# A change to a kernel

A Trainium2 kernel in raw Bass. Each change is traced through the code before it is run; then its result is given, and at the end why.

## The inputs

From the reference program:

~~~python
kernel_name = 'mk_xattn_ffn_d1_seqx_r4_502e00'
~~~

The reference program's inputs, by name, type and shape:

~~~text
x: float32 [2, 1024, 256]
ctx_1024: float32 [2, 154, 256]
mask_BxSxS2_bk0: bool [2, 1024, 154]
L0_xattn_W_attn: float32 [256, 512]
L0_ffn_gate_w: float32 [8, 256]
L0_ffn_w1: float32 [8, 256, 256]
L0_ffn_b1: float32 [8, 256]
L0_ffn_w2: float32 [8, 256, 256]
L0_ffn_b2: float32 [8, 256]
L0_ffn_w3: float32 [8, 256, 256]
L0_ffn_b3: float32 [8, 256]
L0_ffn_sw1: float32 [512, 256]
L0_ffn_sw2: float32 [512, 256]
L0_ffn_sw3: float32 [256, 512]
~~~

## The kernel

This version passes the check below. Parts that the changes do not touch are left out, as marked.

~~~python
from contextlib import ExitStack
import concourse.bass as bass
from concourse import mybir
F32 = mybir.dt.float32
F32R = mybir.dt.float32r
BF16 = mybir.dt.bfloat16
I32 = mybir.dt.int32
U8 = mybir.dt.uint8
ALU = mybir.AluOpType
ACT = mybir.ActivationFunctionType
X = mybir.AxisListType.X
P = 128
B, S, D = 2, 1024, 256
KEYS = 154
T = B * S
NT = T // P
TB = NT // B
DC = D // P
NE, TOP = 8, 2
H = 256
FI = 512
REGION = T + P
FILLER = NE * REGION
ROW = D + 4
NCONST = 17
MAXT = (T * TOP + NE * (P - 1)) // P
SKIP = 1 << 20
EPS = 1e-5
NEG = -3.0e38
def bass_xattn_moe(nc, x, enc_t, mask, w_ctx, w_dec, gate_t, sw12, sw3, w13, w2, bias, out):
    ctx = ExitStack()
    with ctx:
        def sb(name, shape, dt=F32):
            return ctx.enter_context(nc.sbuf_tensor(name, shape, dt))
        def bank(name):
            return ctx.enter_context(nc.psum_tensor(name, [P, 512], F32))
        def sem(name):
            return ctx.enter_context(nc.semaphore(name))
        sorted_rows = nc.dram_tensor("sorted_rows", [FILLER + P, ROW], F32, kind="Internal").ap()
        expert_out = nc.dram_tensor("expert_out", [TOP * T, D], F32, kind="Internal").ap()
        x_all = sb("x_all", [P, NT, D])
        w13_hi = sb("w13_hi", [P, NE, DC, 2 * H], F32R)
        w13_lo = sb("w13_lo", [P, NE, DC, 2 * H], F32R)
        w2_hi = sb("w2_hi", [P, NE, DC, D], F32R)
        w2_lo = sb("w2_lo", [P, NE, DC, D], F32R)
# ... lines 46 to 55 left out
        def att(t, e):
            return t[:, e, :, :].rearrange("p c n -> p (c n)")
# ... lines 58 to 66 left out
        nhalf = sb("nhalf", [P, 1])
        desc = sb("desc", [P, 2, NE])
        dest_i = sb("dest_i", [P, NT, TOP], I32)
        fill_blk = sb("fill_blk", [P, ROW])
        next_row = sb("next_row", [P, NE])
        base_row = sb("base_row", [1, NE])
        m128 = sb("m128", [1, NE, NT])
        upto = sb("upto", [1, NE, NE])
        st6 = sb("st6", [P, 2, 6])
        mv = sb("mv", [P, 2, 2])
        ve = sb("ve", [P, 2])
        rstd = sb("rstd", [P, 2])
        xn = sb("xn", [P, 2, D])
        xT_hi = sb("xT_hi", [P, DC, P], F32R)
        xT_lo = sb("xT_lo", [P, DC, P], F32R)
# ... lines 82 to 88 left out
        xn2 = sb("xn2", [P, 4, D])
# ... lines 90 to 96 left out
        logit = sb("logit", [P, 2, NE])
        rmax = sb("rmax", [P, 2])
        ex = sb("ex", [P, 2, NE])
        rsum = sb("rsum", [P, 2])
        rrcp = sb("rrcp", [P, 2])
        score = sb("score", [P, 2, NE])
        cand = sb("cand", [P, 2, NE])
        first = sb("first", [P, 2])
        hot = sb("hot", [P, TOP, 2, NE])
        wgt = sb("wgt", [P, TOP, 2])
        rest = sb("rest", [P, 2, NE])
        member = sb("member", [P, 2, NE], BF16)
# ... lines 109 to 111 left out
        rows = sb("rows", [P, 4, ROW])
# ... lines 113 to 146 left out
        psYe = [psO, psS]
        s_const = sem("constants_made")
        s_gh = sem("gate_hi")
        s_x = [sem("x_pair0"), sem("x_rest")]
        s_mask = sem("mask_loaded")
        s_gate = sem("gate_loaded")
        s_bias = sem("bias_loaded")
        s_ld = [sem("stage0_loaded"), sem("stage1_loaded")]
# ... lines 155 to 157 left out
        s_ehi = sem("expert_w_hi")
        s_elo = sem("expert_w_lo")
# ... lines 160 to 164 left out
        s_bn1, s_mv1, s_ve1, s_rs1, s_xn = sem("ln1_stats"), sem("ln1_mv"), sem("ln1_ve"), sem("ln1_rstd"), sem("xn_ready")
        s_bn2, s_mv2, s_ve2, s_rs2, s_xn2 = sem("ln2_stats"), sem("ln2_mv"), sem("ln2_ve"), sem("ln2_rstd"), sem("xn2_ready")
        s_t1, s_xh, s_xl = sem("xT_psum"), sem("xT_hi_ready"), sem("xT_lo_ready")
# ... lines 168 to 171 left out
        s_gl, s_lg = sem("gate_logits"), sem("logits_copied")
# ... lines 173 to 176 left out
        s_rt = sem("route_step")
        s_lc = sem("route_shifted")
        s_re = sem("route_exp")
        s_mem = sem("members_ready")
        s_rk = sem("ranks")
        s_rr = sem("ranks_read")
        s_wr = sem("weights_ready")
        s_pos = sem("pos_ready")
        s_row = sem("rows_scaled")
        s_sc = [sem(f"rows_scattered{k}") for k in range(4)]
        s_tb = sem("table_step")
        s_tab = sem("table_ready")
        s_fill = sem("filler_written")
# ... lines 190 to 199 left out
        s_pv, s_pp, s_pg = sem("passed_dve"), sem("passed_pe"), sem("passed_pool")
        block = ctx.enter_context(nc.Block())
        def apart(engine, passed):
            engine.sem_inc(passed, 1)
        def past(i, n):
            return not isinstance(i, int) or i >= n
        NSET = 5
        wctx_hi = hT_hi[:, :, :].rearrange("p a b -> p (a b)").rearrange("p (c n) -> p c n", c=DC)
        wctx_lo = hT_lo[:, :, :].rearrange("p a b -> p (a b)").rearrange("p (c n) -> p c n", c=DC)
        def setup_parts(n):
            raw = stage[:, n % 2, :]
            if n == 0:
                r = raw[:, 0:B * DC * KEYS].rearrange("p (b c k) -> p b c k", b=B, c=DC)
                return [(r[:, b], encT_hi[:, b, :, 0:KEYS], encT_lo[:, b, :, 0:KEYS]) for b in range(B)]
            if n == 1:
                return [(raw[:, 0:512].rearrange("p (c n) -> p c n", c=DC), wctx_hi, wctx_lo),
                        (raw[:, 512:1024].rearrange("p (c n) -> p c n", c=DC), wdec_hi, wdec_lo)]
            if n < 4:
                return [(raw, sw12_hi[:, n - 2, :], sw12_lo[:, n - 2, :])]
            return [(raw, sw3_hi[:, :, :].rearrange("p c n -> p (c n)"), sw3_lo[:, :, :].rearrange("p c n -> p (c n)"))]
        def w13_raw():
            return stage[:, 1, :]
        def w2_raw():
            return stage[:, 0, 0:DC * D]
        def flat(t, e):
            return t[:, bass.ds(e, 1), :, :].rearrange("p a c n -> p (a c n)")
        def comb(c):
            return bias_all[:, :, :].rearrange("p e n -> p (e n)").rearrange("p (k s t d) -> p k s t d", k=3, s=TOP, t=4)[:, c % 3]
# ... lines 228 to 240 left out
            def load_w13(e):
                sp.dma_start(w13_raw().rearrange("p (c n) -> p c n", c=DC), w13.rearrange("e (c p) n -> p e c n", p=P)[:, bass.ds(e, 1)].rearrange("p a c n -> p (a c) n")).then_inc(s_ld[1], 16)
            def load_w2(e):
                sp.dma_start(w2_raw().rearrange("p (c n) -> p c n", c=DC), w2.rearrange("e (c p) n -> p e c n", p=P)[:, bass.ds(e, 1)].rearrange("p a c n -> p (a c) n")).then_inc(s_ld[0], 16)
# ... lines 245 to 273 left out
            def load_rows(j, k, reuse):
                if reuse is not None:
                    sp.wait_ge(s_ix, reuse)
                r = sp.value_load(trow_i[0:1, bass.ds(j, 1)], min_val=0, max_val=FILLER)
                sp.dma_start(rin[:, k, :], sorted_rows[bass.ds(r, P), :]).then_inc(s_rin[k], 16)
# ... lines 279 to 289 left out
            def load_comb(c):
                for s in range(TOP):
                    sp.dma_start(comb(c)[:, s], yv[:, s, c // 2, (c % 2) * 4:(c % 2) * 4 + 4, :]).then_inc(s_c[c % 3], 16)
# ... lines 293 to 303 left out
            def three(o, lh, ll, rh, rl, start, stop):
                pe.matmul(o, lh, rh, start=start, stop=False)
                pe.matmul(o, lh, rl, start=False, stop=False)
                return pe.matmul(o, ll, rh, start=False, stop=stop)
# ... lines 308 to 388 left out
            def ranks(n):
                pe.wait_ge(s_mem, n)
                m0, m1 = member[:, 0, :], member[:, 1, :]
                pe.matmul(psPT[:, 256:264], earlier[:], m0, start=True, stop=True)
                pe.matmul(psPT[:, 264:272], earlier[:], m1, start=True, stop=False)
                pe.matmul(psPT[:, 264:272], ones[:], m0, start=False, stop=True)
                pe.matmul(psPT[:, 272:280], ones[:], m0, start=True, stop=False)
                pe.matmul(psPT[:, 272:280], ones[:], m1, start=False, stop=True).then_inc(s_rk, 1)
# ... lines 397 to 456 left out
        def _(act):
            xv = x.rearrange("b (p t) d -> p b t d", t=TB)
            act.dma_start(gate_raw[:], gate_t.rearrange("(c p) e -> p c e", p=P)).then_inc(s_gate, 16)
            act.dma_start(mask_sb[:, :, :].rearrange("p (b t) k -> p b (t k)", b=B), mask.rearrange("b (p t) k -> p b (t k)", t=TB)).then_inc(s_mask, 16)
            act.dma_start(x_all[:, 2:TB, :], xv[:, 0, 2:TB, :]).then_inc(s_x[1], 16)
            act.dma_start(x_all[:, TB:NT, :], xv[:, 1]).then_inc(s_x[1], 16)
            for n in range(NSET):
                act.wait_ge(s_ld[n % 2], [16, 32, 32, 48, 48][n])
                for raw, hi, _ in setup_parts(n):
                    mm = act.activation(hi, raw, ACT.Copy)
                mm.then_inc(s_shi, 1)
                if n == 1:
                    for b in range(B):
                        act.wait_ge(s_ew, b + 1)
                        act.activation(encW_hi[:, b].rearrange("p c n -> p (c n)"), [psG, psU][b][:, :], ACT.Copy).then_inc(s_ewh, 1)
            def evac(done, t, out, ps, ready):
                act.wait_ge(done, t)
                act.activation(out, ps, ACT.Copy).then_inc(ready, 1)
            def step(i, u, pair, attn=True, mid=True, tail=True):
                if attn:
                    evac(s_t1, i + 1, xT_hi[:, :, :], psX[:, 0:D].rearrange("p (c n) -> p c n", c=DC), s_xh)
                if tail:
                    evac(s_ht, i - 1, hT_hi[:, :, :], psHT[:, :].rearrange("p (c n) -> p c n", c=4), s_hh)
                if attn:
                    act.wait_ge(s_nm, i + 1)
                    if past(i, 2):
                        act.wait_ge(s_tp, i - 1)
                    act.activation(probs[:, u % 2, 0:KEYS], smk[:], ACT.Exp, bias=negmax[:, 0:1],
                                   accum_out=psum_p[:, u % 2:u % 2 + 1]).then_inc(s_ex, 1)
                if mid:
                    evac(s_t2, i, x2T_hi[:, :, :], psX2[:, 0:D].rearrange("p (c n) -> p c n", c=DC), s_x2h)
                    act.wait_ge(s_g, i)
                    if past(i, 2):
                        act.wait_ge(s_gs, i - 1)
                    act.activation(tanh_g[:], psG[:, :], ACT.Tanh, scale=0.5).then_inc(s_th, 1)
                if attn:
                    evac(s_tp, i + 1, pT_hi[:, :, :], psPT[:, 0:256].rearrange("p (c n) -> p c n", c=2), s_ph)
                if mid and u % 2 == 0:
                    act.wait_ge(s_lc, pair)
                    act.activation(ex[:, :, :], ex[:, :, :], ACT.Exp).then_inc(s_re, 1)
            step(0, 0, 0, mid=False, tail=False)
            step(1, 1, 0, tail=False)
            step(2, 2, 1)
            step(3, 3, 1)
            with act.Fori(1, NT // 4) as q:
                for u in range(4):
                    step(4 * q + u, u, 2 * q + u // 2)
            step(16, 0, 8, attn=False)
            step(17, 1, 8, attn=False, mid=False)
            act.wait_ge(s_o, NT)
            act.wait_ge(s_s, NT)
            for e in (6, 7):
                act.wait_ge(s_ld[1], 16 * (4 + e))
                act.activation(flat(w13_hi, e), w13_raw(), ACT.Copy).then_inc(s_lhi, 1)
                act.wait_ge(s_ld[0], 16 * (4 + e))
                act.activation(flat(w2_hi, e), w2_raw(), ACT.Copy).then_inc(s_lhi, 1)
            def estep(i, u, q, new=True, up=True, down=True):
                if new:
                    k = u % 2
# ... lines 516 to 536 left out
        def _(v):
            for t in (encT_hi, encT_lo):
                v.memset(t.bitcast(F32)[:, :, :, KEYS:256], 0.0).then_inc(s_pad, 1)
            v.memset(probs[:, :, KEYS:256], 0.0).then_inc(s_pad, 1)
            def ln_stats(src, k, bn, mvs, n):
                v.bn_stats(st6[:, k, :], src).then_inc(bn, 1)
                v.wait_ge(bn, n)
                if not isinstance(n, int):
                    apart(v, s_pv)
                v.bn_aggr(mv[:, k, :], st6[:, k, :]).then_inc(mvs, 1)
            def ln1_stats(t, n):
                ln_stats(xt(t), 0, s_bn1, s_mv1, n)
            def ln1_apply(t, k, n):
                v.wait_ge(s_rs1, n)
                if past(n, 3):
                    v.wait_ge(s_t1, n - 2)
                v.tensor_scalar(xn[:, k, :], xt(t), mv[:, 0, 0:1], rstd[:, 0:1], ALU.subtract, ALU.mult).then_inc(s_xn, 1)
            def xt(t):
                if isinstance(t, int):
                    return x_all[:, t, :]
                return x_all[:, bass.ds(t, 1), :].rearrange("p a d -> p (a d)")
            v.wait_ge(s_x[0], 16)
            ln1_stats(0, 1)
            for n in range(NSET):
                v.wait_ge(s_shi, n + 1)
                for raw, hi, lo in setup_parts(n):
                    mm = v.tensor_tensor(lo, raw, hi.bitcast(F32), ALU.subtract)
                mm.then_inc(s_slo, 1)
                if n == 0:
                    ln1_apply(0, 0, 1)
                if n == 1:
                    for b in range(B):
                        v.wait_ge(s_ewh, b + 1)
                        v.tensor_tensor(encW_lo[:, b].rearrange("p c n -> p (c n)"), [psG, psU][b][:, :],
                                        encW_hi[:, b].rearrange("p c n -> p (c n)").bitcast(F32), ALU.subtract).then_inc(s_ewl, 1)
            v.wait_ge(s_gate, 16)
            v.tensor_copy(gate_hi[:, :, :], gate_raw[:, :, :]).then_inc(s_gh, 1)
            v.wait_ge(s_gh, 1)
            v.tensor_tensor(gate_lo[:, :, :], gate_raw[:, :, :], gate_hi[:, :, :].bitcast(F32), ALU.subtract).then_inc(s_gate, 1)
            v.wait_ge(s_mask, 16)
            def lo(ready_hi, n, out, ps, hi, ready):
                v.wait_ge(ready_hi, n)
                v.tensor_tensor(out, ps, hi.bitcast(F32), ALU.subtract).then_inc(ready, 1)
            def step(i, u, pair, attn=True, mid=True, tail=True, nxt=True):
                if mid:
                    v.wait_ge(s_o, i)
                    v.tensor_tensor(xt(i - 1), psO[:, 0:D], xt(i - 1), ALU.add).then_inc(s_x1, 1)
                    v.wait_ge(s_x1, i)
                    if not isinstance(i, int):
                        apart(v, s_pv)
                    ln_stats(xt(i - 1), 1, s_bn2, s_mv2, i)
                if attn:
                    lo(s_xh, i + 1, xT_lo[:, :, :], psX[:, 0:D].rearrange("p (c n) -> p c n", c=DC), xT_hi[:, :, :], s_xl)
                if tail:
                    lo(s_hh, i - 1, hT_lo[:, :, :], psHT[:, :].rearrange("p (c n) -> p c n", c=4), hT_hi[:, :, :], s_hl)
                if attn:
                    v.wait_ge(s_s, i + 1)
                    if past(i, 1):
                        v.wait_ge(s_ex, i)
                    v.scalar_tensor_tensor(out=smk[:], in0=mt(i), scalar=NEG, in1=psS[:, 0:KEYS], op0=ALU.mult, op1=ALU.add).then_inc(s_sm, 1)
                    v.wait_ge(s_sm, i + 1)
                    v.tensor_reduce(negmax[:], smk[:], X, ALU.max, negate=True).then_inc(s_nm, 1)
                if mid:
                    v.wait_ge(s_rs2, i)
                    if u % 2 == 1 and past(i, 5):
                        v.wait_ge(s_row, 8 * (pair - 1))
                    v.tensor_scalar(xn2[:, (u - 1) % 4, :], xt(i - 1), mv[:, 1, 0:1], rstd[:, 1:2], ALU.subtract, ALU.mult).then_inc(s_xn2, 1)
                if attn:
                    v.wait_ge(s_ex, i + 1)
                    v.reciprocal(prcp[:, u % 2:u % 2 + 1], psum_p[:, u % 2:u % 2 + 1]).then_inc(s_rc, 1)
                    v.wait_ge(s_rc, i + 1)
                    v.tensor_scalar(probs[:, u % 2, 0:KEYS], probs[:, u % 2, 0:KEYS], prcp[:, u % 2:u % 2 + 1], None, ALU.mult).then_inc(s_p, 1)
                if mid:
                    lo(s_x2h, i, x2T_lo[:, :, :], psX2[:, 0:D].rearrange("p (c n) -> p c n", c=DC), x2T_hi[:, :, :], s_x2l)
                if tail:
                    v.wait_ge(s_z, i - 1)
                    v.scalar_tensor_tensor(out=xt(i - 2), in0=psX[:, D:2 * D], scalar=0.5, in1=xt(i - 2), op0=ALU.mult, op1=ALU.add).then_inc(s_zd, 1)
                if nxt:
                    if isinstance(i, int) and i == 1:
                        v.wait_ge(s_x[1], 32)
                    ln1_stats(i + 1, i + 2)
                if mid:
                    v.wait_ge(s_gl, i)
                    v.tensor_copy(logit[:, (u - 1) % 2, :], psX2[:, D:D + NE]).then_inc(s_lg, 1)
                    v.wait_ge(s_th, i)
                    if past(i, 2):
                        v.wait_ge(s_ht, i - 1)
                    v.scalar_tensor_tensor(out=gsil[:], in0=tanh_g[:], scalar=1.0, in1=psG[:, :], op0=ALU.add, op1=ALU.mult).then_inc(s_gs, 1)
                if nxt:
                    ln1_apply(i + 1, (u + 1) % 2, i + 2)
                if attn:
                    lo(s_ph, i + 1, pT_lo[:, :, :], psPT[:, 0:256].rearrange("p (c n) -> p c n", c=2), pT_hi[:, :, :], s_pl)
                if mid:
                    if u % 2 == 0:
                        route(pair)
                    v.wait_ge(s_u, i)
                    v.wait_ge(s_gs, i)
                    v.tensor_tensor(hid[:], gsil[:], psU[:, :], ALU.mult).then_inc(s_h, 1)
                    if u % 2 == 1 and past(i, 3):
                        place(pair)
            def mt(t):
                if isinstance(t, int):
                    return mask_sb[:, t, :]
                return mask_sb[:, bass.ds(t, 1), :].rearrange("p a d -> p (a d)")
            RSTEPS = 17
            def over_e(a):
                return a.unsqueeze(2).to_broadcast([P, 2, NE])
            def route(n):
                done = [0]
                def chain(ins):
                    done[0] += 1
                    ins.then_inc(s_rt, 1)
                    v.wait_ge(s_rt, RSTEPS * (n - 1) + done[0])
                v.wait_ge(s_lg, 2 * n)
                chain(v.tensor_reduce(rmax[:], logit[:, :, :], X, ALU.max))
                v.tensor_tensor(ex[:, :, :], logit[:, :, :], over_e(rmax[:]), ALU.subtract).then_inc(s_lc, 1)
                v.wait_ge(s_re, n)
                chain(v.tensor_reduce(rsum[:], ex[:, :, :], X, ALU.add))
                chain(v.reciprocal(rrcp[:], rsum[:]))
                chain(v.tensor_tensor(score[:, :, :], ex[:, :, :], over_e(rrcp[:]), ALU.mult))
                if past(n, 2):
                    v.wait_ge(s_row, 8 * (n - 1))
                for s in range(TOP):
                    src = score if s == 0 else rest
                    chain(v.tensor_reduce(wgt[:, s, :], src[:, :, :], X, ALU.max))
                    chain(v.tensor_tensor(cand[:, :, :], src[:, :, :], over_e(wgt[:, s, :]), ALU.is_equal))
                    chain(v.tensor_tensor(cand[:, :, :], cand[:, :, :], desc[:, :, :], ALU.mult))
                    chain(v.tensor_reduce(first[:], cand[:, :, :], X, ALU.max))
                    chain(v.tensor_tensor(hot[:, s, :, :], cand[:, :, :], over_e(first[:]), ALU.is_equal))
                    if s == 0:
                        chain(v.scalar_tensor_tensor(out=rest[:, :, :], in0=hot[:, 0, :, :], scalar=-2.0, in1=score[:, :, :], op0=ALU.mult, op1=ALU.add))
                v.tensor_tensor(member[:, :, :], hot[:, 0, :, :], hot[:, 1, :, :], ALU.add).then_inc(s_mem, 1)
            def place(n):
                base = RSTEPS * (n - 1) + 15
                v.wait_ge(s_rk, n)
                v.tensor_tensor(rank[:, :, :], psPT[:, 256:272].rearrange("p (t e) -> p t e", t=2),
                                next_row[:, :].unsqueeze(1).to_broadcast([P, 2, NE]), ALU.add).then_inc(s_rt, 1)
                v.wait_ge(s_rt, base + 1)
                v.tensor_tensor(next_row[:, :], psPT[:, 272:280], next_row[:, :], ALU.add).then_inc(s_rr, 1)
                v.tensor_tensor(rsel[:, :, :, :].rearrange("p s t e -> p s (t e)"), hot[:, :, :, :].rearrange("p s t e -> p s (t e)"),
                                rank[:, :, :].rearrange("p t e -> p (t e)").unsqueeze(1).to_broadcast([P, TOP, 2 * NE]), ALU.mult).then_inc(s_rt, 1)
                v.wait_ge(s_rt, base + 2)
                if past(n, 2):
                    for k in range(4):
                        v.wait_ge(s_sc[k], 16 * (n - 1))
                with nc.allow_low_precision(reason="one row number of each sum, under 2^24, is not 0: exact"):
                    v.tensor_reduce(pos_i[:, :, :], rsel[:, :, :, :], X, ALU.add).then_inc(s_pos, 1)
            v.wait_ge(s_const, NCONST)
            step(0, 0, 0, mid=False, tail=False)
            step(1, 1, 0, tail=False)
            step(2, 2, 1)
            step(3, 3, 1)
            with v.Fori(1, NT // 4 - 1) as q:
                for u in range(4):
                    step(4 * q + u, u, 2 * q + u // 2)
            for i in range(12, NT):
                step(i, i % 4, i // 2, nxt=i + 1 < NT)
            step(16, 0, 8, attn=False, nxt=False)
            place(NT // 2)
            lo(s_hh, NT, hT_lo[:, :, :], psHT[:, :].rearrange("p (c n) -> p c n", c=4), hT_hi[:, :, :], s_hl)
            done = [0]
            def chain(ins):
                done[0] += 1
                ins.then_inc(s_tb, 1)
                v.wait_ge(s_tb, done[0])
            v.wait_ge(s_rr, NT // 2)
            chain(v.tensor_tensor(cnt[:], next_row[0:1, :], base_row[:], ALU.subtract))
            v.tensor_copy(fill_i[:], next_row[0:1, :]).then_inc(s_tab, 1)
# ... lines 705 to 714 left out
            chain(v.scalar_tensor_tensor(out=trow2[:], in0=trow[:], scalar=128.0, in1=trow2[:], op0=ALU.mult, op1=ALU.add))
            v.tensor_scalar(te_i[:], te[:], float(NE - 1), None, ALU.min).then_inc(s_tab, 1)
            v.tensor_scalar(trow_i[:], trow2[:], float(FILLER), None, ALU.min).then_inc(s_tab, 1)
            v.wait_ge(s_z, NT)
            v.scalar_tensor_tensor(out=xt(NT - 1), in0=psX[:, D:2 * D], scalar=0.5, in1=xt(NT - 1), op0=ALU.mult, op1=ALU.add).then_inc(s_zd, 1)
            for e in (6, 7):
                for k, (wh, wl, raw) in enumerate(((w13_hi, w13_lo, w13_raw()), (w2_hi, w2_lo, w2_raw()))):
                    v.wait_ge(s_lhi, 2 * (e - 6) + k + 1)
                    v.tensor_tensor(flat(wl, e), raw, flat(wh, e).bitcast(F32), ALU.subtract).then_inc(s_llo, 1)
            v.wait_ge(s_bias, 16)
            v.wait_ge(s_tab, 3)
            def estep(i, u, q, new=True, up=True, down=True, dest=True):
                if dest:
                    k = (u - 2) % 4
                    if past(i, 6):
                        v.wait_ge(s_ys[k], 16 * (q - 1 if u < 2 else q))
                        if not isinstance(i, int):
                            apart(v, s_pv)
                    v.tensor_copy(dest_row[:, k:k + 1], rin[:, k, D:D + 1].bitcast(I32)).then_inc(s_ix, 1)
                if new:
                    k = u % 2
# ... lines 736 to 746 left out
                if down:
# ... lines 748 to 751 left out
                    v.tensor_tensor(yb[:, (u - 3) % 2, :], psYe[(u - 3) % 2][:, 0:D],
                                    bias_all[:, bass.ds(e, 1), 2 * H:3 * H].rearrange("p a n -> p (a n)"), ALU.add).then_inc(s_yb, 1)
            for i in range(8):
                estep(i, i % 4, i // 4, up=i >= 1, down=i >= 3, dest=i >= 2)
# ... lines 756 to 760 left out
            for c in range(4):
                v.wait_ge(s_c[c % 3], 32 if c < 3 else 64)
                v.tensor_tensor(x_all[:, 4 * c:4 * c + 4, :], x_all[:, 4 * c:4 * c + 4, :], comb(c)[:, 0], ALU.add).then_inc(s_c1, 1)
                v.wait_ge(s_c1, c + 1)
                v.tensor_tensor(x_all[:, 4 * c:4 * c + 4, :], x_all[:, 4 * c:4 * c + 4, :], comb(c)[:, 1], ALU.add).then_inc(s_c2, 1)
        @block.gpsimd
        def _(g):
            made = [0]
            def make(ins):
                made[0] += 1
                return ins.then_inc(s_const, 1)
            make(g.memset(nhalf[:], -0.5))
            make(g.memset(ident[:], 0.0))
# ... lines 774 to 787 left out
            make(g.iota(m128[:], pattern=[[0, NE], [P, NT]], base=0, channel_multiplier=0, allow_small_or_imprecise_dtypes=True))
            make(g.iota(tile_no[:, :, :], pattern=[[1, MAXT], [0, NE]], base=0, channel_multiplier=0, allow_small_or_imprecise_dtypes=True))
            assert made[0] == NCONST
            def rstd_of(k, mvs, n, ves, out):
                g.wait_ge(mvs, n)
                if not isinstance(n, int):
                    apart(g, s_pg)
                g.tensor_scalar(ve[:, k:k + 1], mv[:, k, 1:2], EPS, None, ALU.add).then_inc(ves, 1)
                g.wait_ge(ves, n)
                g.tensor_tensor(rstd[:, k:k + 1], ve[:, k:k + 1], nhalf[:], ALU.pow).then_inc(out, 1)
            def step(i, u, pair, mid=True, nxt=True):
                if mid:
                    rstd_of(1, s_mv2, i, s_ve2, s_rs2)
                if nxt:
                    rstd_of(0, s_mv1, i + 2, s_ve1, s_rs1)
                if mid and u % 2 == 0:
                    g.wait_ge(s_mem, pair)
                    for t in range(2):
                        for c in range(TOP):
                            k = 2 * t + c
                            if past(i, 4):
                                g.wait_ge(s_sc[k], 16 * (pair - 1))
                                apart(g, s_pg)
                            g.tensor_copy(rows[:, k, D:D + 1].bitcast(I32), dest(i - 2 + t, c)).then_inc(s_row, 1)
                            g.tensor_scalar(rows[:, k, 0:D], xn2[:, (u - 2 + t) % 4, :], wgt[:, c, t:t + 1], None, ALU.mult).then_inc(s_row, 1)
                if past(i, 4) and (not isinstance(i, int) or i < NT):
                    split(pair - 2, u % 2)
                if u % 2 == 1 and past(i, 3):
                    scatter(pair)
            def scatter(n):
                g.wait_ge(s_pos, n)
                g.wait_ge(s_row, 8 * n)
                if not isinstance(n, int):
                    apart(g, s_pg)
                for t in range(2):
                    for s in range(TOP):
                        k = 2 * t + s
                        g.indirect_dma_start(out=sorted_rows, out_offset=bass.IndirectOffsetOnAxis(ap=pos_i[:, s, t:t + 1], axis=0),
                                             in_=rows[:, k, :], in_offset=None).then_inc(s_sc[k], 16)
            def dest(t, c):
                if isinstance(t, int):
                    return dest_i[:, t, c:c + 1]
                return dest_i[:, bass.ds(t, 1), c:c + 1].rearrange("p a s -> p (a s)")
            def split(e, odd):
                wh, wl, raw, k = (w2_hi, w2_lo, w2_raw(), 0) if odd else (w13_hi, w13_lo, w13_raw(), 1)
                g.wait_ge(s_ld[k], 16 * (e + 4))
                g.tensor_copy(flat(wh, e), raw).then_inc(s_ehi, 1)
                g.wait_ge(s_ehi, 2 * e + 1 + odd)
                g.tensor_tensor(flat(wl, e), raw, flat(wh, e).bitcast(F32), ALU.subtract).then_inc(s_elo, 1)
            rstd_of(0, s_mv1, 1, s_ve1, s_rs1)
            for i in range(4):
                step(i, i, i // 2, mid=i >= 1)
            with g.Fori(1, NT // 4 - 1) as q:
                for u in range(4):
                    step(4 * q + u, u, 2 * q + u // 2)
            for i in range(12, NT):
                step(i, i % 4, i // 2, nxt=i + 1 < NT)
            step(16, 0, 8, nxt=False)
            scatter(NT // 2)
            def ytail(j, k, n, s):
                g.wait_ge(s_yb, n)
                if s is not None:
                    g.wait_ge(s_ys[k], s)
                g.tensor_tensor(yout[k], yb[:, k % 2, :], u13[k][:, H:2 * H], ALU.mult).then_inc(s_yo, 1)
                g.wait_ge(s_yo, n)
                apart(g, s_pg)
                g.indirect_dma_start(out=expert_out, out_offset=bass.IndirectOffsetOnAxis(ap=dest_row[:, k:k + 1], axis=0),
                                     in_=yout[k], in_offset=None, bounds_check=TOP * T - 1, oob_is_err=False).then_inc(s_ys[k], 16)
            for j in range(4):
                ytail(j, j, j + 1, None)
# ... lines 858 to 862 left out
def kernel(x, ctx_1024, mask_BxSxS2_bk0, L0_xattn_W_attn, L0_ffn_gate_w, L0_ffn_w1, L0_ffn_b1,
# ... lines 864 to 883 left out
    args = [nc.dram_tensor(name, a.shape, mybir.dt.from_np(a.dtype), kind="ExternalInput").ap() for name, a in arrays.items()]
    args.append(nc.dram_tensor("out", (B, S, D), F32, kind="ExternalOutput").ap())
# ... lines 886 to 889 left out
~~~

## The check

Each version is built for the chip and then run in the instruction-level simulator with its race detector on. The run must end, and the outputs must be finite and agree with the reference within bounds. A version can fail by a data race, a semaphore race, a deadlock, NaN or inf, wrong values, a read of memory that it has not written, or a refusal by the build. The simulator fills memory that was never written with NaN and refuses most reads of bytes that still belong to an earlier tile. The race detector takes semaphore waits and drains, with what follows from them, as order. Queue order serves between TensorE's matmuls and transposes, except in the row-tile case below; on another engine it does not order a compute instruction's write after an earlier compute instruction's read, whatever the distance. It also counts as data races, when nothing orders them, two engines on one PSUM bank and 32-partition quadrant, reads included; two matmuls from different row tiles of one tiling mode into one bank and quadrant; and two Pool instructions in which different Q7 cores both read or both write the same 16 partitions, the cores being counted from each operand's start partition. A wait on an engine's compute instruction covers its earlier compute instructions. Most reads of SBUF or PSUM bytes last written under another tensor's name are refused, padding included.

## Change 1, to the kernel above

~~~diff
--- before.py
+++ after.py
@@ -72,10 +72,14 @@
         base_row = sb("base_row", [1, NE])
         m128 = sb("m128", [1, NE, NT])
         upto = sb("upto", [1, NE, NE])
-        st6 = sb("st6", [P, 2, 6])
-        mv = sb("mv", [P, 2, 2])
-        ve = sb("ve", [P, 2])
-        rstd = sb("rstd", [P, 2])
+        st1 = sb("st1", [P, TB, 6])
+        mv1 = sb("mv1", [P, NT, 2])
+        ve1 = sb("ve1", [P, NT])
+        rstd1 = sb("rstd1", [P, NT])
+        st2 = sb("st2", [P, 6])
+        mv2 = sb("mv2", [P, 2])
+        ve2 = sb("ve2", [P, 1])
+        rstd2 = sb("rstd2", [P, 1])
         xn = sb("xn", [P, 2, D])
         xT_hi = sb("xT_hi", [P, DC, P], F32R)
         xT_lo = sb("xT_lo", [P, DC, P], F32R)
@@ -147,7 +151,7 @@
         psYe = [psO, psS]
         s_const = sem("constants_made")
         s_gh = sem("gate_hi")
-        s_x = [sem("x_pair0"), sem("x_rest")]
+        s_x = [sem("x_pair0"), sem("x_batch0"), sem("x_batch1")]
         s_mask = sem("mask_loaded")
         s_gate = sem("gate_loaded")
         s_bias = sem("bias_loaded")
@@ -183,6 +187,7 @@
         s_wr = sem("weights_ready")
         s_pos = sem("pos_ready")
         s_row = sem("rows_scaled")
+        s_dst = sem("row_destinations")
         s_sc = [sem(f"rows_scattered{k}") for k in range(4)]
         s_tb = sem("table_step")
         s_tab = sem("table_ready")
@@ -459,7 +464,7 @@
             act.dma_start(gate_raw[:], gate_t.rearrange("(c p) e -> p c e", p=P)).then_inc(s_gate, 16)
             act.dma_start(mask_sb[:, :, :].rearrange("p (b t) k -> p b (t k)", b=B), mask.rearrange("b (p t) k -> p b (t k)", t=TB)).then_inc(s_mask, 16)
             act.dma_start(x_all[:, 2:TB, :], xv[:, 0, 2:TB, :]).then_inc(s_x[1], 16)
-            act.dma_start(x_all[:, TB:NT, :], xv[:, 1]).then_inc(s_x[1], 16)
+            act.dma_start(x_all[:, TB:NT, :], xv[:, 1]).then_inc(s_x[2], 16)
             for n in range(NSET):
                 act.wait_ge(s_ld[n % 2], [16, 32, 32, 48, 48][n])
                 for raw, hi, _ in setup_parts(n):
@@ -494,6 +499,22 @@
                 if mid and u % 2 == 0:
                     act.wait_ge(s_lc, pair)
                     act.activation(ex[:, :, :], ex[:, :, :], ACT.Exp).then_inc(s_re, 1)
+                    if not isinstance(i, int) or i < NT - 2:
+                        split_hi(pair - 1)
+                if u % 2 == 1 and past(i, 3):
+                    scale(pair, (u - 3) % 4)
+            def split_hi(e):
+                for k, (wh, raw) in ((1, (w13_hi, w13_raw())), (0, (w2_hi, w2_raw()))):
+                    act.wait_ge(s_ld[k], 16 * (e + 4))
+                    act.activation(flat(wh, e), raw, ACT.Copy).then_inc(s_ehi, 1)
+            def scale(n, slot):
+                act.wait_ge(s_mem, n)
+                for t in range(2):
+                    for c in range(TOP):
+                        k = 2 * t + c
+                        if past(n, 2):
+                            act.wait_ge(s_sc[k], 16 * (n - 1))
+                        act.activation(rows[:, k, 0:D], xn2[:, slot + t, :], ACT.Copy, scale=wgt[:, c, t:t + 1]).then_inc(s_row, 1)
             step(0, 0, 0, mid=False, tail=False)
             step(1, 1, 0, tail=False)
             step(2, 2, 1)
@@ -538,37 +559,39 @@
             for t in (encT_hi, encT_lo):
                 v.memset(t.bitcast(F32)[:, :, :, KEYS:256], 0.0).then_inc(s_pad, 1)
             v.memset(probs[:, :, KEYS:256], 0.0).then_inc(s_pad, 1)
-            def ln_stats(src, k, bn, mvs, n):
-                v.bn_stats(st6[:, k, :], src).then_inc(bn, 1)
-                v.wait_ge(bn, n)
-                if not isinstance(n, int):
-                    apart(v, s_pv)
-                v.bn_aggr(mv[:, k, :], st6[:, k, :]).then_inc(mvs, 1)
-            def ln1_stats(t, n):
-                ln_stats(xt(t), 0, s_bn1, s_mv1, n)
-            def ln1_apply(t, k, n):
-                v.wait_ge(s_rs1, n)
-                if past(n, 3):
-                    v.wait_ge(s_t1, n - 2)
-                v.tensor_scalar(xn[:, k, :], xt(t), mv[:, 0, 0:1], rstd[:, 0:1], ALU.subtract, ALU.mult).then_inc(s_xn, 1)
+            def ln1_stats(a, b):
+                for t in range(a, b):
+                    v.bn_stats(st1[:, t % TB, :], x_all[:, t, :]).then_inc(s_bn1, 1)
+                v.wait_ge(s_bn1, b)
+                for t in range(a, b):
+                    v.bn_aggr(mv1[:, t, :], st1[:, t % TB, :]).then_inc(s_mv1, 1)
+            def ln1_apply(t, k):
+                if past(t, 2):
+                    v.wait_ge(s_t1, t - 1)
+                m, r = ((mv1[:, t, 0:1], rstd1[:, t:t + 1]) if isinstance(t, int) else
+                        (mv1[:, bass.ds(t, 1), 0:1].rearrange("p a b -> p (a b)"), rstd1[:, bass.ds(t, 1)]))
+                v.tensor_scalar(xn[:, k, :], xt(t), m, r, ALU.subtract, ALU.mult).then_inc(s_xn, 1)
             def xt(t):
                 if isinstance(t, int):
                     return x_all[:, t, :]
                 return x_all[:, bass.ds(t, 1), :].rearrange("p a d -> p (a d)")
             v.wait_ge(s_x[0], 16)
-            ln1_stats(0, 1)
+            ln1_stats(0, 2)
             for n in range(NSET):
                 v.wait_ge(s_shi, n + 1)
                 for raw, hi, lo in setup_parts(n):
                     mm = v.tensor_tensor(lo, raw, hi.bitcast(F32), ALU.subtract)
                 mm.then_inc(s_slo, 1)
                 if n == 0:
-                    ln1_apply(0, 0, 1)
+                    v.wait_ge(s_rs1, 1)
+                    ln1_apply(0, 0)
                 if n == 1:
                     for b in range(B):
                         v.wait_ge(s_ewh, b + 1)
                         v.tensor_tensor(encW_lo[:, b].rearrange("p c n -> p (c n)"), [psG, psU][b][:, :],
                                         encW_hi[:, b].rearrange("p c n -> p (c n)").bitcast(F32), ALU.subtract).then_inc(s_ewl, 1)
+                    v.wait_ge(s_x[1], 16)
+                    ln1_stats(2, TB)
             v.wait_ge(s_gate, 16)
             v.tensor_copy(gate_hi[:, :, :], gate_raw[:, :, :]).then_inc(s_gh, 1)
             v.wait_ge(s_gh, 1)
@@ -578,61 +601,95 @@
                 v.wait_ge(ready_hi, n)
                 v.tensor_tensor(out, ps, hi.bitcast(F32), ALU.subtract).then_inc(ready, 1)
             def step(i, u, pair, attn=True, mid=True, tail=True, nxt=True):
+                odd = u % 2 == 1 and mid and past(i, 3)
+                even = u % 2 == 0 and mid
                 if mid:
                     v.wait_ge(s_o, i)
                     v.tensor_tensor(xt(i - 1), psO[:, 0:D], xt(i - 1), ALU.add).then_inc(s_x1, 1)
+                    if odd:
+                        route(pair, 4)
                     v.wait_ge(s_x1, i)
                     if not isinstance(i, int):
                         apart(v, s_pv)
-                    ln_stats(xt(i - 1), 1, s_bn2, s_mv2, i)
+                    v.bn_stats(st2[:], xt(i - 1)).then_inc(s_bn2, 1)
+                    if odd:
+                        route(pair, 5)
                 if attn:
                     lo(s_xh, i + 1, xT_lo[:, :, :], psX[:, 0:D].rearrange("p (c n) -> p c n", c=DC), xT_hi[:, :, :], s_xl)
+                if mid:
+                    v.wait_ge(s_bn2, i)
+                    if not isinstance(i, int):
+                        apart(v, s_pv)
+                    v.bn_aggr(mv2[:], st2[:]).then_inc(s_mv2, 1)
+                if odd:
+                    route(pair, 6)
                 if tail:
                     lo(s_hh, i - 1, hT_lo[:, :, :], psHT[:, :].rearrange("p (c n) -> p c n", c=4), hT_hi[:, :, :], s_hl)
+                if odd:
+                    route(pair, 7)
                 if attn:
                     v.wait_ge(s_s, i + 1)
                     if past(i, 1):
                         v.wait_ge(s_ex, i)
                     v.scalar_tensor_tensor(out=smk[:], in0=mt(i), scalar=NEG, in1=psS[:, 0:KEYS], op0=ALU.mult, op1=ALU.add).then_inc(s_sm, 1)
+                    if odd:
+                        route(pair, 8)
                     v.wait_ge(s_sm, i + 1)
                     v.tensor_reduce(negmax[:], smk[:], X, ALU.max, negate=True).then_inc(s_nm, 1)
+                if odd:
+                    route(pair, 9)
                 if mid:
                     v.wait_ge(s_rs2, i)
                     if u % 2 == 1 and past(i, 5):
-                        v.wait_ge(s_row, 8 * (pair - 1))
-                    v.tensor_scalar(xn2[:, (u - 1) % 4, :], xt(i - 1), mv[:, 1, 0:1], rstd[:, 1:2], ALU.subtract, ALU.mult).then_inc(s_xn2, 1)
+                        v.wait_ge(s_row, 4 * (pair - 1))
+                    v.tensor_scalar(xn2[:, (u - 1) % 4, :], xt(i - 1), mv2[:, 0:1], rstd2[:, 0:1], ALU.subtract, ALU.mult).then_inc(s_xn2, 1)
+                if odd:
+                    route(pair, 10)
                 if attn:
                     v.wait_ge(s_ex, i + 1)
                     v.reciprocal(prcp[:, u % 2:u % 2 + 1], psum_p[:, u % 2:u % 2 + 1]).then_inc(s_rc, 1)
+                    if odd:
+                        route(pair, 11)
                     v.wait_ge(s_rc, i + 1)
                     v.tensor_scalar(probs[:, u % 2, 0:KEYS], probs[:, u % 2, 0:KEYS], prcp[:, u % 2:u % 2 + 1], None, ALU.mult).then_inc(s_p, 1)
+                if odd:
+                    route(pair, 12)
                 if mid:
                     lo(s_x2h, i, x2T_lo[:, :, :], psX2[:, 0:D].rearrange("p (c n) -> p c n", c=DC), x2T_hi[:, :, :], s_x2l)
+                if odd:
+                    route(pair, 13)
                 if tail:
                     v.wait_ge(s_z, i - 1)
                     v.scalar_tensor_tensor(out=xt(i - 2), in0=psX[:, D:2 * D], scalar=0.5, in1=xt(i - 2), op0=ALU.mult, op1=ALU.add).then_inc(s_zd, 1)
+                if odd:
+                    route(pair, 14)
                 if nxt:
-                    if isinstance(i, int) and i == 1:
-                        v.wait_ge(s_x[1], 32)
-                    ln1_stats(i + 1, i + 2)
+                    ln1_apply(i + 1, (u + 1) % 2)
                 if mid:
                     v.wait_ge(s_gl, i)
                     v.tensor_copy(logit[:, (u - 1) % 2, :], psX2[:, D:D + NE]).then_inc(s_lg, 1)
+                    if odd:
+                        route(pair, 15)
                     v.wait_ge(s_th, i)
                     if past(i, 2):
                         v.wait_ge(s_ht, i - 1)
                     v.scalar_tensor_tensor(out=gsil[:], in0=tanh_g[:], scalar=1.0, in1=psG[:, :], op0=ALU.add, op1=ALU.mult).then_inc(s_gs, 1)
-                if nxt:
-                    ln1_apply(i + 1, (u + 1) % 2, i + 2)
+                if odd:
+                    route(pair, 16)
+                if even:
+                    route(pair, 0)
                 if attn:
                     lo(s_ph, i + 1, pT_lo[:, :, :], psPT[:, 0:256].rearrange("p (c n) -> p c n", c=2), pT_hi[:, :, :], s_pl)
                 if mid:
-                    if u % 2 == 0:
-                        route(pair)
+                    if even:
+                        route(pair, 1)
                     v.wait_ge(s_u, i)
                     v.wait_ge(s_gs, i)
                     v.tensor_tensor(hid[:], gsil[:], psU[:, :], ALU.mult).then_inc(s_h, 1)
-                    if u % 2 == 1 and past(i, 3):
+                    if even:
+                        route(pair, 2)
+                        route(pair, 3)
+                    if odd:
                         place(pair)
             def mt(t):
                 if isinstance(t, int):
@@ -641,31 +698,43 @@
             RSTEPS = 17
             def over_e(a):
                 return a.unsqueeze(2).to_broadcast([P, 2, NE])
-            def route(n):
-                done = [0]
-                def chain(ins):
-                    done[0] += 1
-                    ins.then_inc(s_rt, 1)
-                    v.wait_ge(s_rt, RSTEPS * (n - 1) + done[0])
-                v.wait_ge(s_lg, 2 * n)
-                chain(v.tensor_reduce(rmax[:], logit[:, :, :], X, ALU.max))
-                v.tensor_tensor(ex[:, :, :], logit[:, :, :], over_e(rmax[:]), ALU.subtract).then_inc(s_lc, 1)
-                v.wait_ge(s_re, n)
-                chain(v.tensor_reduce(rsum[:], ex[:, :, :], X, ALU.add))
-                chain(v.reciprocal(rrcp[:], rsum[:]))
-                chain(v.tensor_tensor(score[:, :, :], ex[:, :, :], over_e(rrcp[:]), ALU.mult))
-                if past(n, 2):
-                    v.wait_ge(s_row, 8 * (n - 1))
-                for s in range(TOP):
-                    src = score if s == 0 else rest
-                    chain(v.tensor_reduce(wgt[:, s, :], src[:, :, :], X, ALU.max))
-                    chain(v.tensor_tensor(cand[:, :, :], src[:, :, :], over_e(wgt[:, s, :]), ALU.is_equal))
-                    chain(v.tensor_tensor(cand[:, :, :], cand[:, :, :], desc[:, :, :], ALU.mult))
-                    chain(v.tensor_reduce(first[:], cand[:, :, :], X, ALU.max))
-                    chain(v.tensor_tensor(hot[:, s, :, :], cand[:, :, :], over_e(first[:]), ALU.is_equal))
-                    if s == 0:
-                        chain(v.scalar_tensor_tensor(out=rest[:, :, :], in0=hot[:, 0, :, :], scalar=-2.0, in1=score[:, :, :], op0=ALU.mult, op1=ALU.add))
-                v.tensor_tensor(member[:, :, :], hot[:, 0, :, :], hot[:, 1, :, :], ALU.add).then_inc(s_mem, 1)
+            def route(n, k):
+                if k == 0:
+                    v.wait_ge(s_lg, 2 * n)
+                elif k == 1:
+                    v.wait_ge(s_rt, RSTEPS * (n - 1) + 1)
+                elif k == 2:
+                    v.wait_ge(s_re, n)
+                else:
+                    v.wait_ge(s_rt, RSTEPS * (n - 1) + k - 1)
+                if k == 5 and past(n, 2):
+                    v.wait_ge(s_row, 4 * (n - 1))
+                s = 0 if k < 11 else 1
+                src = score if k < 11 else rest
+                if k == 0:
+                    v.tensor_reduce(rmax[:], logit[:, :, :], X, ALU.max).then_inc(s_rt, 1)
+                elif k == 1:
+                    v.tensor_tensor(ex[:, :, :], logit[:, :, :], over_e(rmax[:]), ALU.subtract).then_inc(s_lc, 1)
+                elif k == 2:
+                    v.tensor_reduce(rsum[:], ex[:, :, :], X, ALU.add).then_inc(s_rt, 1)
+                elif k == 3:
+                    v.reciprocal(rrcp[:], rsum[:]).then_inc(s_rt, 1)
+                elif k == 4:
+                    v.tensor_tensor(score[:, :, :], ex[:, :, :], over_e(rrcp[:]), ALU.mult).then_inc(s_rt, 1)
+                elif k in (5, 11):
+                    v.tensor_reduce(wgt[:, s, :], src[:, :, :], X, ALU.max).then_inc(s_rt, 1)
+                elif k in (6, 12):
+                    v.tensor_tensor(cand[:, :, :], src[:, :, :], over_e(wgt[:, s, :]), ALU.is_equal).then_inc(s_rt, 1)
+                elif k in (7, 13):
+                    v.tensor_tensor(cand[:, :, :], cand[:, :, :], desc[:, :, :], ALU.mult).then_inc(s_rt, 1)
+                elif k in (8, 14):
+                    v.tensor_reduce(first[:], cand[:, :, :], X, ALU.max).then_inc(s_rt, 1)
+                elif k in (9, 15):
+                    v.tensor_tensor(hot[:, s, :, :], cand[:, :, :], over_e(first[:]), ALU.is_equal).then_inc(s_rt, 1)
+                elif k == 10:
+                    v.scalar_tensor_tensor(out=rest[:, :, :], in0=hot[:, 0, :, :], scalar=-2.0, in1=score[:, :, :], op0=ALU.mult, op1=ALU.add).then_inc(s_rt, 1)
+                elif k == 16:
+                    v.tensor_tensor(member[:, :, :], hot[:, 0, :, :], hot[:, 1, :, :], ALU.add).then_inc(s_mem, 1)
             def place(n):
                 base = RSTEPS * (n - 1) + 15
                 v.wait_ge(s_rk, n)
@@ -683,15 +752,21 @@
                     v.tensor_reduce(pos_i[:, :, :], rsel[:, :, :, :], X, ALU.add).then_inc(s_pos, 1)
             v.wait_ge(s_const, NCONST)
             step(0, 0, 0, mid=False, tail=False)
+            v.wait_ge(s_x[2], 16)
+            ln1_stats(TB, NT)
+            v.wait_ge(s_rs1, 2)
             step(1, 1, 0, tail=False)
             step(2, 2, 1)
             step(3, 3, 1)
+            v.wait_ge(s_rs1, 3)
             with v.Fori(1, NT // 4 - 1) as q:
                 for u in range(4):
                     step(4 * q + u, u, 2 * q + u // 2)
             for i in range(12, NT):
                 step(i, i % 4, i // 2, nxt=i + 1 < NT)
             step(16, 0, 8, attn=False, nxt=False)
+            for k in range(4, 17):
+                route(NT // 2, k)
             place(NT // 2)
             lo(s_hh, NT, hT_lo[:, :, :], psHT[:, :].rearrange("p (c n) -> p c n", c=4), hT_hi[:, :, :], s_hl)
             done = [0]
@@ -788,35 +863,37 @@
             make(g.iota(m128[:], pattern=[[0, NE], [P, NT]], base=0, channel_multiplier=0, allow_small_or_imprecise_dtypes=True))
             make(g.iota(tile_no[:, :, :], pattern=[[1, MAXT], [0, NE]], base=0, channel_multiplier=0, allow_small_or_imprecise_dtypes=True))
             assert made[0] == NCONST
-            def rstd_of(k, mvs, n, ves, out):
-                g.wait_ge(mvs, n)
+            def rstd1_of(a, b, n):
+                g.wait_ge(s_mv1, b)
+                g.tensor_scalar(ve1[:, a:b], mv1[:, a:b, 1], EPS, None, ALU.add).then_inc(s_ve1, 1)
+                g.wait_ge(s_ve1, n)
+                g.tensor_tensor(rstd1[:, a:b], ve1[:, a:b], nhalf[:, 0:1].to_broadcast([P, b - a]), ALU.pow).then_inc(s_rs1, 1)
+            def rstd2_of(n):
+                g.wait_ge(s_mv2, n)
                 if not isinstance(n, int):
                     apart(g, s_pg)
-                g.tensor_scalar(ve[:, k:k + 1], mv[:, k, 1:2], EPS, None, ALU.add).then_inc(ves, 1)
-                g.wait_ge(ves, n)
-                g.tensor_tensor(rstd[:, k:k + 1], ve[:, k:k + 1], nhalf[:], ALU.pow).then_inc(out, 1)
-            def step(i, u, pair, mid=True, nxt=True):
-                if mid:
-                    rstd_of(1, s_mv2, i, s_ve2, s_rs2)
-                if nxt:
-                    rstd_of(0, s_mv1, i + 2, s_ve1, s_rs1)
-                if mid and u % 2 == 0:
-                    g.wait_ge(s_mem, pair)
-                    for t in range(2):
-                        for c in range(TOP):
-                            k = 2 * t + c
-                            if past(i, 4):
-                                g.wait_ge(s_sc[k], 16 * (pair - 1))
-                                apart(g, s_pg)
-                            g.tensor_copy(rows[:, k, D:D + 1].bitcast(I32), dest(i - 2 + t, c)).then_inc(s_row, 1)
-                            g.tensor_scalar(rows[:, k, 0:D], xn2[:, (u - 2 + t) % 4, :], wgt[:, c, t:t + 1], None, ALU.mult).then_inc(s_row, 1)
-                if past(i, 4) and (not isinstance(i, int) or i < NT):
-                    split(pair - 2, u % 2)
+                g.tensor_scalar(ve2[:], mv2[:, 1:2], EPS, None, ALU.add).then_inc(s_ve2, 1)
+                g.wait_ge(s_ve2, n)
+                g.tensor_tensor(rstd2[:], ve2[:], nhalf[:], ALU.pow).then_inc(s_rs2, 1)
+            def step(i, u, pair):
+                rstd2_of(i)
                 if u % 2 == 1 and past(i, 3):
-                    scatter(pair)
+                    if not isinstance(i, int) or i < NT - 2:
+                        split_lo(pair - 1)
+                    dests(pair, i - 3)
+                if u % 2 == 0 and past(i, 4):
+                    scatter(pair - 1)
+            def dests(n, t):
+                if past(n, 2):
+                    for k in range(4):
+                        g.wait_ge(s_sc[k], 16 * (n - 1))
+                    apart(g, s_pg)
+                d = dest_i[:, t:t + 2, :] if isinstance(t, int) else dest_i[:, bass.ds(t, 2), :]
+                g.tensor_copy(rows[:, :, D].bitcast(I32), d.rearrange("p a s -> p (a s)")).then_inc(s_dst, 1)
             def scatter(n):
                 g.wait_ge(s_pos, n)
-                g.wait_ge(s_row, 8 * n)
+                g.wait_ge(s_row, 4 * n)
+                g.wait_ge(s_dst, n)
                 if not isinstance(n, int):
                     apart(g, s_pg)
                 for t in range(2):
@@ -824,25 +901,21 @@
                         k = 2 * t + s
                         g.indirect_dma_start(out=sorted_rows, out_offset=bass.IndirectOffsetOnAxis(ap=pos_i[:, s, t:t + 1], axis=0),
                                              in_=rows[:, k, :], in_offset=None).then_inc(s_sc[k], 16)
-            def dest(t, c):
-                if isinstance(t, int):
-                    return dest_i[:, t, c:c + 1]
-                return dest_i[:, bass.ds(t, 1), c:c + 1].rearrange("p a s -> p (a s)")
-            def split(e, odd):
-                wh, wl, raw, k = (w2_hi, w2_lo, w2_raw(), 0) if odd else (w13_hi, w13_lo, w13_raw(), 1)
-                g.wait_ge(s_ld[k], 16 * (e + 4))
-                g.tensor_copy(flat(wh, e), raw).then_inc(s_ehi, 1)
-                g.wait_ge(s_ehi, 2 * e + 1 + odd)
-                g.tensor_tensor(flat(wl, e), raw, flat(wh, e).bitcast(F32), ALU.subtract).then_inc(s_elo, 1)
-            rstd_of(0, s_mv1, 1, s_ve1, s_rs1)
-            for i in range(4):
-                step(i, i, i // 2, mid=i >= 1)
-            with g.Fori(1, NT // 4 - 1) as q:
+            def split_lo(e):
+                for k, (wh, wl, raw) in enumerate(((w13_hi, w13_lo, w13_raw()), (w2_hi, w2_lo, w2_raw()))):
+                    g.wait_ge(s_ehi, 2 * e + 1 + k)
+                    g.tensor_tensor(flat(wl, e), raw, flat(wh, e).bitcast(F32), ALU.subtract).then_inc(s_elo, 1)
+            rstd1_of(0, 2, 1)
+            rstd1_of(2, TB, 2)
+            rstd1_of(TB, NT, 3)
+            for i in range(1, 8):
+                step(i, i % 4, i // 2)
+            with g.Fori(2, NT // 4 - 1) as q:
                 for u in range(4):
                     step(4 * q + u, u, 2 * q + u // 2)
-            for i in range(12, NT):
-                step(i, i % 4, i // 2, nxt=i + 1 < NT)
-            step(16, 0, 8, nxt=False)
+            for i in range(12, NT + 1):
+                step(i, i % 4, i // 2)
+            dests(NT // 2, NT - 2)
             scatter(NT // 2)
             def ytail(j, k, n, s):
                 g.wait_ge(s_yb, n)
~~~

### Trace

1. Hunks in order.
- Tiles: st6, mv, ve, rstd become st1 [P,8,6], mv1 [P,16,2], ve1, rstd1 [P,16], and st2, mv2, ve2, rstd2.
- s_x gets a third semaphore; s_dst is new; the second-batch load moves to s_x[2].
- ACT gains split_hi (even steps, s_ehi) and scale (odd steps, s_row).
- DVE: layer-norm-1 statistics are batched, route is cut into stages 0 to 16 over two steps, and waits on s_row use 4 instead of 8.
- Pool: rstd1_of, rstd2_of, dests (s_dst), split_lo (s_elo); scatter is one step later; the loop starts at q=2.

2. Are the batched statistics ordered? `ln1_stats(0, 2)` raises s_bn1 to 2, waits for 2, and aggregates to s_mv1=2. The batch 2..7 waits `s_x[1], 16` (one DMA now) and reaches 8; the batch 8..15 waits `s_x[2], 16` and reaches 16. The third batch reuses st1 slots 0..7, which earlier bn_aggr instructions read on the same engine. The Trainium skill's Vector page warns that its drain is no data fence. The intervening `v.wait_ge(s_gh, 1)` waits on a later DVE instruction, and such a wait covers the bn_aggr reads. Ordered.

3. Does Pool supply rstd1 in time? The three calls wait s_mv1 2, 8, 16 and raise s_rs1 to 1, 2, 3. Tile 0 waits s_rs1 1, and tile 1 is in the same group. Tile 2 (step 1) follows `v.wait_ge(s_rs1, 2)`. Tiles 8 to 12 come in the loop, i=7..11, after `v.wait_ge(s_rs1, 3)`. nhalf was written by Pool's own memset; the s_ve1 wait covers it. mv1[:, a:b, 1] is a stepped SBUF operand, legal for Pool. Pool reaches rstd2_of(1) only after s_mv1=16, which DVE raises before step 1, so no cycle arises.

4. xn reuse: ln1_apply(t) waits `s_t1, t - 1` for t≥2, the same number as the old n-2 with n=t+1. It now precedes the logit and gsil reads of psX2 and psG. Could PE overwrite those banks sooner? Tile i+1's gate path needs xn2 of the next step and s_x2l, both later DVE instructions, so waits on them cover the earlier reads. The psX read for zd still precedes ln1_apply.

5. mv2, st2, rstd2 are single slots. st2 is rewritten after `s_x1, i`, past bn_aggr of i-1. mv2 is rewritten after `s_bn2, i`, past xn2 of i-1; Pool's read of it ended before s_rs2 i-1. rstd2 is rewritten after s_mv2 i, past DVE's read. All closed.

6. Route counts. s_rt grows at k=0 (1), 2 (2), 3 (3), 4 (4) up to k=15 (15); k=1 raises s_lc, k=16 s_mem. A stage k≥3 waits 17(n-1)+k-1, exactly its predecessor. k=1 waits 1. place adds 16 and 17, so pair n+1 starts at 17n. For pair 1, stages 0..3 run in step 2 and 4..16 in step 3. For pair 8, 0..3 run in step 16 and the printed `for k in range(4, 17)` gives the rest. logit slot 0 is rewritten in the odd step after k=0 and k=1 were waited on. hot, member, cand: place(n-1) waited s_rk and its own s_rt, so PE's read of member has ended.

7. Can ACT and DVE wait on each other? ACT's odd step ends with scale, waiting s_mem n. DVE's k=16 needs s_ex i+1, s_x2h i, s_th i: all issued earlier in that ACT step. k=5 needs s_row 4(n-1), from scale(n-1) two steps back. No cycle in the printed lines.

8. scale's slots: token t sits in slot t mod 4. At i=3 slot 0; at i=5 (u=1) slot 2; in step 17 slot (1-3)%4=2, tokens 14 and 15. xn2 rewrite at i=5 waits s_row 4, scale(1) done. wgt rewrite waits 4(n-1). A per-partition scale pointer on ACT is legal by the ScalarE page of the Trainium skill.

9. rows: ACT writes 0:D, Pool column D, DMA reads. Both writers wait s_sc at 16(n-1); scatter(n-1) runs in Pool step 2n, before dests(n). scatter waits s_pos n, s_row 4n, s_dst n. If an earlier fill by Pool exists, s_mem follows DVE's wait on NCONST, covering it. dests order (a s) equals k=2t+c. Pool i: dests at 3,5,…,15 plus (8, 14); scatter at 4..16 plus the last: eight each.

10. Weight splits. Pool split_lo: i=3..13 odd, e=0..5. ACT split_hi: the guard `not isinstance(i, int) or i < NT - 2` never stops the loop `act.Fori(1, NT // 4)`, i=4..15. At i=14 pair=7, so split_hi(6) also runs: s_ehi reaches 14, and waits are s_ld 160 on both. Is that a fault? Load 6 needs the stage freed by split_lo(5), which Pool does in step 13 after ACT's split_hi(5) in step 12; the load's own lines are left out, so its gate is not visible. Later `for e in (6, 7)` writes w13_hi[6] and w2_hi[6] again with equal values. The two ACT writes are separated by `act.wait_ge(s_s, NT)`, which stands on PE work using ACT's step 15. Pool waits s_ehi at most 12. DVE reads after s_lhi. Redundant, not wrong on printed lines.

11. ranks(n) waits s_mem, now raised late in the odd step and before that step's pT_lo. Its PE placement is left out. If PE issued it in the even step, PE would block; if between the odd transpose and its evacuation, psPT would collide. place stands at the end of odd steps, consistent with ranks late there, after s_pl; the printed lines cannot settle it.

12. Space grows by under 0.5 KiB per partition; the two added semaphores are few. `rows[:, :, D].bitcast(I32)` keeps element size, stepping 260 elements.

13. Weighing: no printed line gives a certain fault. The residual risks are unseen PE placement of ranks and the SP gate of load 6, both hangs or a bank race. The riskiest new access is ACT's scale into rows, closed by `act.wait_ge(s_sc[k], 16 * (n - 1))` and scatter's s_row wait. A pass is expected.

Verdict before the run: it passes the check (chance of passing: 66 in 100).

### Result

The version failed with a data race.

~~~text
RaceCondition: Single-core race (core 0)
WRITE(w13_hi) without proper synchronization with prior op READ(w13_hi) which is PE instruction #869, but this WRITE is only synchronized with PE instructions through #860.
Prior Instruction I-1239 :  PE Matmult out=[dt.float32@psO_set:[[512, 128], [1, 256]]] in=[dt.float32r@w13_hi_set+6656:[[8192, 128], [1, 256]], dt.float32r@pT_lo_set:[[256, 128], [1, 128]]] start_tensor_calc=False stop_tensor_calc=False tile_size=(128, 128) tile_position=(0, 0) 
Current Instruction I-2753 : ACT Activation out=[dt.float32r@w13_hi_set:R[Activation_tmp_2751][[8192, 128], [1, 1024]]] in=[dt.float32@stage_set+1024:[[2048, 128], [1, 1024]], 0, 1, 0] func=ActivationFunctionType.Copy  update:S[expert_w_hi]++1
~~~

## Trying a fix

The message sets an ACT Copy write of `w13_hi` against PE instruction #869, an `att`-style operand read from `w13_hi_set+6656` beside `pT_lo`. An expert takes 2*512 = 1024 elements, so 6656 = 6*1024 + 512 lies in expert 6, whose space likely still holds attention operands. The write reads `stage_set+1024` and raises `expert_w_hi`, hence `split_hi`; it is ordered only behind PE #860. The guard `i < NT - 2` is ineffective inside `act.Fori(1, NT // 4)`: at q=3, u=2, i=14, pair is 7 and `split_hi(6)` runs. Step 10 saw this but called it redundant. Expert 6 must wait for `s_o` and `s_s` at NT, as the later `for e in (6, 7)` does. Steps 12 to 15 unrolled, as on DVE and Pool, make the guard effective; Pool's `split_lo` is already so.

~~~diff
--- before.py
+++ after.py
@@ -520,7 +520,9 @@
             step(2, 2, 1)
             step(3, 3, 1)
-            with act.Fori(1, NT // 4) as q:
+            with act.Fori(1, NT // 4 - 1) as q:
                 for u in range(4):
                     step(4 * q + u, u, 2 * q + u // 2)
+            for i in range(12, NT):
+                step(i, i % 4, i // 2)
             step(16, 0, 8, attn=False)
             step(17, 1, 8, attn=False, mid=False)
~~~

ACT then splits experts 0 to 5 only: step 12 runs `split_hi(5)`, step 14 skips, and `s_ehi` ends at 12, the highest count Pool waits for. Experts 6 and 7 keep their later split behind the PE waits. The unrolled steps have the same waits and slots, with no new space. The remaining risk is a second fault in the last steps, the tail or the left-out expert phase, which the race hid; a pass is likely. Chance of passing: 84 in 100.

The patched version passed the check.

The run confirms that ending ACT's loop before i=12 and tracing steps 12 to 15 as ints removes the race; no second fault shows in the simulator, and the patched version was not run on a chip. The message itself shows PE reading expert 6's part of `w13_hi` beside `pT_lo`; only the name under which that attention operand is placed there stands in left-out lines. The patch cures the fault and adds no wait. Both early splits keep experts 0 to 5; only the compactness of a loop over i = 12..15 is given up.

## Why change 1 failed

The rule is from the check: a write needs a synchronized order after another engine's read. The Trainium skill's overview agrees that engines order only through semaphores. In the first kernel, Pool's `split(pair - 2, u % 2)` reached only expert 5. A chip would likely be harmed (not run): `split_hi(6)` precedes ACT's step 15 evacuations, so tile 15's attention would read expert weights.

The trace in hindsight. Step 10 compared the early write only with the later write of the same expert, assuming that its slot holds nothing else until then.

The printed code argues otherwise. `def att(t, e)` makes a view of one expert slot, and experts 6 and 7 alone are split after `act.wait_ge(s_o, NT)` and `act.wait_ge(s_s, NT)`, which wait for PE's attention work. Asking why those two were held back would have pointed to a live operand in the slot. Step 10's conclusion, "Redundant, not wrong on printed lines", is thus false. Its remark that the s_s wait separates the two ACT writes holds, but does not order the first of them after PE's reads.

Step 13 therefore ranked unseen PE placement and the load gate first, and named ACT's scale into `rows` as the riskiest new access. The patched version passes without touching the placement of `ranks` or the load gate, so the worries of steps 10 and 11 about them are not borne out by the check.

To carry over. When a trip guard of the form `not isinstance(i, int) or i < n` meets a symbolic loop, work out the last index it lets through, and check who still reads the buffer slot that index writes. A slot the code fills only after a late wait may be holding other data until then.
